# A change to a kernel

A Trainium2 kernel in raw Bass. Each change is traced through the code before it is run; then its result is given, and at the end why.

## The inputs

From the reference program:

~~~python
kernel_name = 'mk_gnn_preln_d1_gnn_r8_b0e3b5'
~~~

The reference program's inputs, by name, type and shape:

~~~text
x: float32 [12500, 128]
src: int32 [212500]
dst: int32 [212500]
edge_attr_64: float32 [212500, 64]
L0_gnn_u: float32 [64, 16]
L0_gnn_W1: float32 [193, 256]
L0_gnn_b1: float32 [256]
L0_gnn_g1: float32 [256]
L0_gnn_be1: float32 [256]
L0_gnn_W2: float32 [385, 385]
L0_gnn_b2: float32 [385]
L0_gnn_g2: float32 [385]
L0_gnn_be2: float32 [385]
L0_gnn_W3: float32 [385, 128]
L0_gnn_b3: float32 [128]
~~~

## The kernel

This version passes the check below. Parts that the changes do not touch are left out, as marked.

~~~python
from contextlib import ExitStack
import concourse.bass as bass
from concourse import mybir
F32, I32, U32, BF16 = mybir.dt.float32, mybir.dt.int32, mybir.dt.uint32, mybir.dt.bfloat16
ALU, ACT, AX = mybir.AluOpType, mybir.ActivationFunctionType, mybir.AxisListType
P = 128
EPS = 1e-5
WIN = 128
GT = 4
GE = GT * P
EA_GROUPS = 4
EA_SLOTS = 3
M_SLOTS = 7
Q_SLOTS = 3
M2_SLOTS = 6
SEL_SLOTS = 3
SG = 3
SPAN = 32
EB = SG * P
HALF = GE // 2
NODE_SLOTS = 3
X_GROUPS = 20
X_FIRST = 8
LEAD = 3
HOT_SLOTS = 3
ROW_SLOTS = 4
SMALLEST = 1e-20
def ceil_div(a, b):
    return -(-a // b)
def build(nc, x, src_main, src_tail, dst_main, dst_tail, dst, ea_main, ea_tail, W1, b1, g1, be1, W2, b2, g2, be2, W3, b3, out):
    N, NF = x.shape
    EF, E = ea_tail.shape[0], dst.shape[0]
    L = W1.shape[1]
    D2 = W2.shape[0]
    assert NF == P and L == 2 * P and D2 == NF + L + 1
    KC = D2 // P
    GF = E // GE
    TAIL = E - GF * GE
    assert 0 < TAIL <= P and src_main.shape[1] == GF * GT and 2 * EF == P
    NG = GF + 1
    TCOLS = GF * GT + 1
    BN_ = 4 * P
    EW = max(TCOLS, 3 * BN_)
    NH = ceil_div(N, P)
    NPAD = max(N + WIN, NH * P, 12628)
    NB = ceil_div(N, BN_)
    XL = 2
    NXL = ceil_div(NB, XL)
    FULL_S = GF // SG
    NS = FULL_S + 1
    assert GF == SG * FULL_S + 1 and GT * SPAN == P
    GC = ceil_div(GT * NS, P)
    EAU = ceil_div(GF, EA_GROUPS)
    assert NH <= P and KC == 3 and NB >= 2
    XG_OVER = 4
    def block_nodes(b):
        return min(BN_, N - b * BN_)
    def tiles_of(b):
        return [(t, b * BN_ + t * P, min(P, N - b * BN_ - t * P)) for t in range(ceil_div(block_nodes(b), P))]
    def halves(b):
        return ceil_div(len(tiles_of(b)), 2)
    def groups_of(s):
        return range(s * SG, min(NG, (s + 1) * SG))
    def tiles_of_set(s):
        return sum(tiles(g) for g in groups_of(s))
    def tiles(g):
        return GT if g < GF else 1
    def rows(g):
        return P if g < GF else TAIL
    SET_NODES = N * SG * GE
    def first_set(b):
        return max(0, b * BN_ * E // SET_NODES - 2)
    def last_set(b):
        return min(NS, ceil_div((b + 1) * BN_ * E, SET_NODES) + 1) if b < NB - 1 else NS
    due = []
    for b in range(NB):
        due.append(max(last_set(b), due[-1] + 5) if due else last_set(b))
    LAST = due[-1] + 10
    PRODUCT_STEP = (8, 9, 11, 12, 14, 15, 17, 18, 20)
    ROW_SET = (4, 7, 7)
# ... lines 81 to 91 left out
    assert len(set(product_at) | set(init_at) | set(odd_at) | set(halves_at)) == (3 * KC + 1 + KC) * NB + len(halves_at)
    assert len(stats_at) == KC * NB and NB <= SPAN and all(init_set[s] == 0 or s < first_set(init_set[s]) + 2 for s in init_set)
    P1_d = nc.dram_tensor("P1_d", (N, L), F32, kind="Internal").ap()
    m_d = nc.dram_tensor("m_d", (NG, P, GT * L), F32, kind="Internal").ap()
    range_d = nc.dram_tensor("range_d", (2 * GC, P), F32, kind="Internal").ap()
    with ExitStack() as ctx:
        def sb(name, shape, dt=F32):
            return ctx.enter_context(nc.sbuf_tensor(name, shape, dt))
        def sem(name):
            return ctx.enter_context(nc.semaphore(name))
# ... lines 102 to 107 left out
        x_all = nodes[:, :].rearrange("p (t f) -> p t f", f=NF)
        hT = [nodes[:, BN_ * b:min(BN_ * b + BN_, NH * P)] for b in range(NB)]
        plane = [sums[:, 0, :], sums[:, 1, :], nodes[:, :]]
        def n1_rows(c, b):
            n, c0 = block_nodes(b), b * BN_
            if c:
                return plane[c][:, c0:c0 + n]
            return sums[:, 0, c0 - BN_:c0 - BN_ + n] if b else spare[:, 0:n]
        taken = [1024 * (M_SLOTS + Q_SLOTS + EA_SLOTS)]
        def early(cols, parts=P):
            a = taken[0]
            taken[0] += cols
            assert taken[0] <= 2 * NPAD
            return flat[0:parts, a:a + cols]
        m_s = [flat[:, 1024 * i:1024 * i + 1024] for i in range(M_SLOTS)]
        q_s = [flat[:, 1024 * (M_SLOTS + i):1024 * (M_SLOTS + i + 1)] for i in range(Q_SLOTS)]
        ea_s = [flat[:, 1024 * (M_SLOTS + Q_SLOTS + i):1024 * (M_SLOTS + Q_SLOTS + i + 1)] for i in range(EA_SLOTS)]
        assert M_SLOTS >= ROW_SLOTS + 2 and ROW_SLOTS * BN_ <= 2048
        p1_s = [m_s[i].rearrange("p (t f) -> p t f", t=4) for i in range(ROW_SLOTS)]
        h_row = [flat[:, 1024 * ROW_SLOTS + BN_ * i:1024 * ROW_SLOTS + BN_ * (i + 1)].rearrange("p (t f) -> p t f", t=4)
                 for i in range(ROW_SLOTS)]
        dst_f = sb("dst_f", [P, TCOLS])
        idx = late[:, 0:TCOLS].bitcast(I32)
# ... lines 131 to 149 left out
        at += P // 2
        assert at <= 1024 * M2_SLOTS + 6 * L and 3 * EW <= 1024 * M2_SLOTS
        late_end = at
        at = 1024 * M2_SLOTS
# ... lines 154 to 170 left out
        o_n = [late[:, BN_ * (3 + i):BN_ * (4 + i)].rearrange("p (t f) -> p t f", t=4) for i in range(NODE_SLOTS)]
        ident = sb("ident", [P, P])
        iota = sb("iota", [P, P])
        ones = sb("ones", [P, P])
# ... lines 175 to 194 left out
        free += [late[:, a:a + GE] for a in range(late_end, late.shape[1] - GE + 1, GE)]
        xg_n = min(len(free), X_GROUPS, GF // 12)
        xg = [free[j].rearrange("p (t f) -> p t f", f=NF) for j in range(xg_n)]
        xg_at = [X_FIRST + j * ((GF - X_FIRST - 2) // xg_n) for j in range(xg_n)]
# ... lines 199 to 207 left out
        win_row = early(3 * NS + 4 + 2 * NB, 1)
        assert max(taken[0], grp_end) <= scratch + (XG_OVER + 1) * GE
        CLEAR = xg_at[min(XG_OVER, xg_n - 1)] + 1
        LOAD, RANGE = CLEAR + 2, CLEAR + 5
        ring = []
        for g in range(NG):
            if g + 2 in xg_no:
                ring.append((True, xg_no[g + 2]))
            ring.append((False, g))
        ring_of = {entry: n for n, entry in enumerate(ring)}
        place_m = {g: ring_of[False, g] % LEAD for g in range(NG)}
        place_T = [ring_of[True, j] % LEAD for j in range(xg_n)]
        TURN = next(g for g in range(RANGE + 2, NG) if place_m[g + 1] == LEAD - 1
                    and not any(h in xg_no for h in range(g - 2, g + 6)))
        SEND, BACK = TURN + 2, TURN + 7
        assert BACK < GF
        rng = sb("rng", [P, 2 * GC])
        slot_no = sb("slot_no", [P, 1])
        off_n = sb("off_n", [P, NS])
        base_i = sb("base_i", [1, NS], I32)
        wide = sb("wide", [1, 1])
        wide_i = sb("wide_i", [1, 1], I32)
        a_col = sb("a_col", [P, 2])
        t_col = sb("t_col", [P, 2])
        pick = sb("pick", [P, 2])
        g1_col, be1_col = sb("g1_col", [P, 2]), sb("be1_col", [P, 2])
        bn_col = sb("bn_col", [P, 6, 2])
        MEAN, VAR, SD, RS, C, INV = range(6)
        cnt_s = sb("cnt_s", [NH, 2, P])
        bn2_st = sb("bn2_st", [P, KC, NB, 6])
        bn2_mv = sb("bn2_mv", [P, KC + 1, 2])
        bn2 = sb("bn2", [P, 4, KC + 1])
        fb_hi, fb_lo, fb_eq = sb("fb_hi", [P, GT]), sb("fb_lo", [P, GT]), sb("fb_eq", [P, GT])
        fb_w, fb_t = sb("fb_w", [P, 1]), sb("fb_t", [P, 1])
        psum = ctx.enter_context(nc.psum_tensor("psum", [P, 8, 512], F32))
        ps_m = [psum[:, i:i + 2, :].rearrange("p a b -> p (a b)") for i in (0, 2, 6)]
        ps_tot, ps_cnt = psum[:, 4, :], psum[:, 5, :]
        ps_fin = psum[:, 0, 0:4].rearrange("p (h v) -> p h v", h=2)
        ps_slot = [psum[:, i, 0:L] for i in range(2)]
        ps_seg = psum[:, 2, 0:2 * WIN]
        ps_bc = psum[:, 3, :]
        ps_odd, ps_bias = psum[:, 6, 0:P], psum[:, 6, 0:KC + 1]
        ps_n = [psum[:, 4 + i, :] for i in range(2)]
        ps_T = psum[:, 7, 0:L]
        s_const = sem("s_const")
        s_w1 = sem("s_w1")
        s_w = sem("s_w")
        s_wp = sem("s_wp")
        s_x = [sem(f"s_x{i}") for i in range(NXL)]
        s_ei = sem("s_ei")
        s_clear, s_grp = sem("s_clear"), sem("s_grp")
        s_idx, s_xg = sem("s_idx"), sem("s_xg")
        s_xmv, s_xsd, s_xr, s_xh, s_xT, s_xTs = (sem(n) for n in ("s_xmv", "s_xsd", "s_xr", "s_xh", "s_xT", "s_xTs"))
        s_ei0 = sem("s_ei0")
        s_v = sem("s_v")
        s_sgn = sem("s_sgn")
        s_lnmv = sem("s_lnmv")
        s_lnsd = sem("s_lnsd")
        s_lnr = sem("s_lnr")
        s_h = sem("s_h")
        s_hT = sem("s_hT")
        s_hTs = sem("s_hTs")
        s_p1m = sem("s_p1m")
        s_p1 = sem("s_p1")
        s_p1w = [sem(f"s_p1w{i}") for i in range(ROW_SLOTS)]
        s_rng, s_rngT, s_rngs, s_rngw, s_rngl = (sem(n) for n in ("s_rng", "s_rngT", "s_rngs", "s_rngw", "s_rngl"))
        s_flag = sem("s_flag")
        s_gat = [sem(f"s_gat{i}") for i in range(M_SLOTS)]
        s_ea = [sem(f"s_ea{i}") for i in range(EA_SLOTS)]
        s_eam = sem("s_eam")
# ... lines 278 to 330 left out
        def row_tiles_dma(eng, dram, sbuf, b, to_sbuf, done):
            n = block_nodes(b)
            full = n // P
            parts = []
            if full:
                parts.append((dram[b * BN_:b * BN_ + full * P, :].rearrange("(t p) f -> p t f", p=P), sbuf[:, 0:full, :]))
            if n % P:
                parts.append((dram[b * BN_ + full * P:b * BN_ + n, :], sbuf[0:n % P, full, :]))
            for d, s in parts:
                eng.dma_start(s if to_sbuf else d, d if to_sbuf else s).then_inc(done, 16)
            return len(parts)
        def row_parts(b):
            n = block_nodes(b)
            return (1 if n // P else 0) + (1 if n % P else 0)
        def windows_free(eng):
            for s in range(M_SLOTS):
                eng.wait_ge(s_mw[s], 16 * len(range(s, NG, M_SLOTS)))
            eng.wait_ge(s_st, NG)
            eng.wait_ge(s_eam, NG)
        def full_and_rest(b):
            tl = tiles_of(b)
            full = sum(1 for q in tl if q[2] == P)
            return ([(0, full, P)] if full else []) + [(q[0], 1, q[2]) for q in tl if q[2] < P]
        def slot_count(b, per, slots=2):
            return 16 * sum(per(i) for i in range(b % slots, b + 1, slots))
        def table_written(eng):
            for b in range(max(0, NB - ROW_SLOTS), NB):
                eng.wait_ge(s_p1w[b % ROW_SLOTS], slot_count(b, row_parts, ROW_SLOTS))
        x_parts = [sum(row_parts(b) for b in range(c * XL, min(NB, c * XL + XL))) for c in range(NXL)]
        W1_LOADS, W_LOADS, COLUMN_LOADS = 6, 6, 10
        @block.sync
        def _(sp):
            for c in range(NXL):
                for b in range(c * XL, min(NB, c * XL + XL)):
                    row_tiles_dma(sp, x, x_all[:, 4 * b:min(4 * b + 4, NH), :], b, True, s_x[c])
                if c == 0:
                    for d, s in [(b1_bc[:, :], b1.partition_broadcast(P)), (W1b_bc[:, :], W1[NF, :].partition_broadcast(P)),
# ... lines 368 to 375 left out
            def load_indices():
                sp.wait_ge(s_ei0, 2)
                sp.dma_start(idx[0:TAIL, TCOLS - 1:], src_tail).then_inc(s_ei, 16)
                sp.dma_start(dst_hi_i[:, 0:TCOLS - 1], dst_main).then_inc(s_ei, 16)
                sp.dma_start(dst_hi_i[0:TAIL, TCOLS - 1:], dst_tail).then_inc(s_ei, 16)
            def load_ranges():
                for c in range(GC):
                    n = min(P, GT * FULL_S - c * P)
                    if n > 0:
                        sp.dma_start(grp_i[0:n, c, :], dst[c * EB * P:(c * P + n) * EB].rearrange("(g e) -> g e", e=EB)).then_inc(s_grp, 16)
                for k in range(GT):
                    row = GT * FULL_S + k
                    end = E if k == GT - 1 else FULL_S * SG * GE + (k + 1) * P
                    sp.dma_start(grp_i[row % P:row % P + 1, row // P, :],
                                 dst[end - EB:end].rearrange("(g e) -> g e", g=1)).then_inc(s_grp, 16)
            def load_ea(u):
                if u >= EA_SLOTS:
                    sp.wait_ge(s_eam, EA_GROUPS * (u - EA_SLOTS + 1))
                a = u * EA_GROUPS * HALF
                n = min(EA_GROUPS * HALF, GF * HALF - a)
                sp.dma_start(ea_s[u % EA_SLOTS][:, 0:n], ea_main[:, a:a + n]).then_inc(s_ea[u % EA_SLOTS], 16)
            for b in range(NB):
                sp.wait_ge(s_p1, b + 1)
                row_tiles_dma(sp, P1_d, p1_s[b % ROW_SLOTS], b, False, s_p1w[b % ROW_SLOTS])
                if b == 0:
                    load_indices()
                    sp.dma_start(ea_t[:, :], ea_tail).then_inc(s_eat, 16)
                for u in range(min(EA_SLOTS, EAU)):
                    if b == min(XL + u, NB - 1):
                        load_ea(u)
            for g in range(NG):
                u = g // EA_GROUPS + 1
                if g % EA_GROUPS == EA_GROUPS - 1 and u + EA_SLOTS - 1 < EAU:
                    load_ea(u + EA_SLOTS - 1)
                sp.wait_ge(s_m, g + 1)
# ... lines 411 to 442 left out
            sp.wait_ge(s_n1s, KC * NB)
            for b in range(min(NODE_SLOTS, NB)):
                row_tiles_dma(sp, x, x_n[b], b, True, s_xn[b])
            for b in range(NB):
# ... lines 447 to 449 left out
                if b + NODE_SLOTS < NB:
                    row_tiles_dma(sp, x, x_n[i], b + NODE_SLOTS, True, s_xn[i])
            for b in range(max(0, NB - NODE_SLOTS), NB):
                sp.wait_ge(s_out[b % NODE_SLOTS], slot_count(b, row_parts, NODE_SLOTS))
        @block.gpsimd
        def _(pool):
            pool.memset(idx[:, TCOLS - 1:], 0).then_inc(s_ei0, 1)
            pool.memset(dst_hi_i[:, TCOLS - 1:], 0).then_inc(s_ei0, 1)
            pool.memset(ident[:, :], 0.0).then_inc(s_const, 1)
            pool.iota(iota[:, :], pattern=[[1, P]], base=0, channel_multiplier=0,
                      allow_small_or_imprecise_dtypes=True).then_inc(s_const, 1)
# ... lines 461 to 465 left out
            pool.wait_ge(s_const, 6)
            pool.affine_select(out=ident[:, :], in_=ident[:, :], compare_op=ALU.not_equal, fill=1.0, base=0,
                               pattern=[[-1, P]], channel_multiplier=1).then_inc(s_const, 1)
            pool.wait_ge(s_idx, 16)
# ... lines 470 to 500 left out
            def scale(b):
                n, c0 = block_nodes(b), b * BN_
                pool.wait_ge(s_scale, b + 1)
                v = sums[:, :, c0:c0 + n]
                pool.tensor_tensor(v, v, scale_bc[:, 0:n].unsqueeze(1).to_broadcast([P, 2, n]), ALU.mult).then_inc(s_n0, 1)
# ... lines 506 to 524 left out
                                       dst_f[:, s * SG * GT:s * SG * GT + n].unsqueeze(2).to_broadcast([P, n, SPAN]),
                                       iota[:, 0:SPAN].unsqueeze(1).to_broadcast([P, n, SPAN]), ALU.subtract).then_inc(s_diff, 1)
            with pool.Else():
                pool.wait_ge(s_B, 1)
                for b in range(NB):
                    scale(b)
        @block.scalar
        def _(act):
            act.dma_start(idx[:, 0:TCOLS - 1], src_main).then_inc(s_idx, 16)
            with nc.allow_non_contiguous_dma(reason="a few hundred parameters, once"):
                for v, c in ((g2, g2c), (be2, be2c), (b2, b2c), (W2[NF, :], W2bc)):
                    act.dma_start(c[:, 0:KC], v[0:KC * P].rearrange("(c p) -> p c", p=P)).then_inc(s_wp, 16)
                    act.dma_start(c[:, KC:], v[KC * P:].partition_broadcast(P)).then_inc(s_wp, 16)
                for v, c in ((g1, g1_col), (be1, be1_col)):
                    act.dma_start(c[:, :], v.rearrange("(h p) -> p h", p=P)).then_inc(s_wp, 16)
            act.wait_ge(s_const, 7)
            def chunk_tiles(c):
                return 4 * XL * c, min(4 * NB, 4 * XL * (c + 1))
            def ln_sqrt(c):
                a, z = chunk_tiles(c)
                act.wait_ge(s_lnmv, c + 1)
                act.activation(ln_r[:, a:z], ln_mv[:, a:z, 1], ACT.Sqrt, bias=eps[:, 0:1]).then_inc(s_lnsd, 1)
            def h_rows(b):
                if b >= ROW_SLOTS:
                    act.wait_ge(s_hT, b - ROW_SLOTS + 1)
                for t, a, r in tiles_of(b):
                    i = 4 * b + t
                    ins = act.activation(h_row[b % ROW_SLOTS][0:r, t, :], x_all[0:r, i, :], ACT.Relu,
                                         bias=ln_b[0:r, i:i + 1], scale=ln_r[0:r, i:i + 1])
                ins.then_inc(s_h, 1)
            def hT_copy(b):
                n = block_nodes(b)
                act.wait_ge(s_hT, b + 1)
                act.activation(hT[b][:, 0:n], psum[:, 6 + b % 2, 0:n], ACT.Copy).then_inc(s_hTs, 1)
            for c in range(min(2, NXL)):
                ln_sqrt(c)
            for b in range(NB):
                c = b // XL
                if b % XL == 0:
                    act.wait_ge(s_lnr, c + 1)
                h_rows(b)
                if b >= 1:
                    hT_copy(b - 1)
                if b % XL == XL - 1 and c + 2 < NXL:
                    ln_sqrt(c + 2)
            hT_copy(NB - 1)
            for g in range(NG):
                r, w = rows(g), tiles(g) * L
                act.wait_ge(s_m, g + 1)
                if g >= Q_SLOTS:
                    act.wait_ge(s_st, g - Q_SLOTS + 1)
                act.activation(q_s[g % Q_SLOTS][0:r, 0:w], m_s[g % M_SLOTS][0:r, 0:w], ACT.Square).then_inc(s_q, 1)
                if g + 8 in xg_no:
                    j = xg_no[g + 8]
                    act.wait_ge(s_xmv, j + 1)
                    act.activation(xg_r[:, 4 * j:4 * j + 4], xg_mv[:, 4 * j:4 * j + 4, 1], ACT.Sqrt,
                                   bias=eps[:, 0:1]).then_inc(s_xsd, 1)
                if g + 7 in xg_no:
                    j = xg_no[g + 7]
                    act.wait_ge(s_xr, j + 1)
                    for k in range(GT):
                        ins = act.activation(xg[j][:, k, :], xg[j][:, k, :], ACT.Relu,
                                             bias=xg_b[:, 4 * j + k:4 * j + k + 1], scale=xg_r[:, 4 * j + k:4 * j + k + 1])
                    ins.then_inc(s_xh, 1)
                if g + 4 in xg_no:
                    j = xg_no[g + 4]
                    act.wait_ge(s_xT, j + 1)
                    act.activation(xg[j][:, :, :], ps_m[place_T[j]][:, 0:GE].rearrange("p (t e) -> p t e", t=GT),
                                   ACT.Copy).then_inc(s_xTs, 1)
            act.wait_ge(s_var, 1)
            act.activation(bn_col[:, SD, :], bn_col[:, VAR, :], ACT.Sqrt, bias=eps[:, 0:1]).then_inc(s_sd, 1)
            def init_block(b):
                n, c0 = block_nodes(b), b * BN_
                act.wait_ge(s_empty, b + 1)
                act.wait_ge(s_tcol, 1)
                for h in range(2):
                    ins = act.activation(sums[:, h, c0:c0 + n], ps_bc[:, 0:n], ACT.Copy, scale=t_col[:, h:h + 1])
                ins.then_inc(s_init, 1)
            def scale_rows(b):
                n = block_nodes(b)
                act.wait_ge(s_inv, sum(halves(i) for i in range(b + 1)))
                if b:
                    act.wait_ge(s_n0, b)
                act.activation(scale_bc[:, 0:n], ps_bc[:, 0:n], ACT.Copy).then_inc(s_scale, 1)
            def node_rows(b, c):
                n, c0 = block_nodes(b), b * BN_
                act.wait_ge(s_n1, KC * b + (KC if c else 1))
                if c:
                    act.wait_ge(s_oddacc, b + 1)
                act.wait_ge(s_b2, 1)
                act.activation(n1_rows(c, b), ps_n[(KC * b + c) % 2][:, 0:n], ACT.Identity, bias=b2c[:, c:c + 1]).then_inc(s_n1s, 1)
            def copy_odd():
                act.wait_ge(s_oddacc, NB)
                act.activation(odd_row[:, :], ps_odd, ACT.Copy).then_inc(s_oddrow, 1)
            windows_free(act)
            act.wait_ge(s_cnt, NG)
# ... lines 621 to 623 left out
            with act.If_eq(flag, 0):
                def place_slots(s):
                    if s >= 2:
                        act.wait_ge(s_place, s - 1)
                    act.activation(dist[:, s % 2, :], iota[:, 0:WIN], ACT.Abs, bias=off_n[:, s:s + 1]).then_inc(s_dist, 1)
                    act.wait_ge(s_dist, s + 1)
                    if s >= 3:
                        act.wait_ge(s_seg, s - 2)
                    act.activation(place[:, s % 3, :], dist[:, s % 2, :], ACT.Relu,
                                   bias=ones[:, 0:1], scale=-1.0).then_inc(s_place, 1)
                def select_slots(s):
                    v = sel[:, s % SEL_SLOTS, 0:tiles_of_set(s), :]
                    act.wait_ge(s_diff, s + 1)
                    act.activation(v, v, ACT.Abs).then_inc(s_far, 1)
                    act.wait_ge(s_far, s + 1)
                    act.activation(v, v, ACT.Relu, bias=ones[:, 0:1], scale=-1.0).then_inc(s_sel, 1)
                select_slots(0)
                place_slots(0)
                for s in range(LAST):
# ... lines 643 to 651 left out
                    if s < NS:
                        act.wait_ge(s_l1, groups_of(s)[-1] + 1)
                        if s >= 2:
                            act.wait_ge(s_seg, s - 1)
                        act.activation(slot_s[:, s % 2, :], ps_slot[s % 2], ACT.Copy).then_inc(s_slot, 1)
                copy_odd()
            with act.Else():
# ... lines 659 to 670 left out
            for b in range(NB):
                n, half = block_nodes(b), 2 * P if b == 0 else BN_
                for a in range(0, n, half):
                    for c in range(KC):
                        v = n1_rows(c, b)[:, a:min(n, a + half)]
                        ins = act.activation(v, v, ACT.Relu, bias=bn2[:, 3, c:c + 1], scale=bn2[:, 2, c:c + 1])
                    ins.then_inc(s_r2, 1)
# ... lines 678 to 682 left out
        def _(dve):
            steps = [0]
            def step(ins):
                steps[0] += 1
                ins.then_inc(s_v, 1)
                dve.wait_ge(s_v, steps[0])
            dve.wait_ge(s_const, 7)
            def ln_stats(c):
                lo, hi = c * XL, min(NB, c * XL + XL)
                dve.wait_ge(s_x[c], 16 * x_parts[c])
                tl = [(4 * b + t, r) for b in range(lo, hi) for t, _, r in tiles_of(b)]
                for i, r in tl:
                    ins = dve.bn_stats(ln_st[0:r, i, :], x_all[0:r, i, :])
                step(ins)
                for i, r in tl:
                    ins = dve.bn_aggr(ln_mv[0:r, i, :], ln_st[0:r, i, :])
                ins.then_inc(s_lnmv, 1)
            def ln_scale(c):
                a, z = 4 * XL * c, min(4 * NB, 4 * XL * (c + 1))
                dve.wait_ge(s_lnsd, c + 1)
                step(dve.reciprocal(ln_r[:, a:z], ln_r[:, a:z]))
                dve.scalar_tensor_tensor(ln_b[:, a:z], ln_mv[:, a:z, 0], -1.0, ln_r[:, a:z],
                                         ALU.mult, ALU.mult).then_inc(s_lnr, 1)
            dve.memset(ln_mv[:, :, :], 0.0)
            step(dve.memset(odd_col[:, :, :], 0.0))
            ln_stats(0)
            dve.wait_ge(s_w1, 16 * W1_LOADS)
            step(dve.tensor_scalar(sgn[:, :], g1_bc[:, :], 0.0, 2.0, ALU.is_ge, ALU.mult))
# ... lines 711 to 715 left out
            def table_rows(b):
                dve.wait_ge(s_p1m, b + 1)
                if b >= ROW_SLOTS:
                    dve.wait_ge(s_p1w[b % ROW_SLOTS], slot_count(b - ROW_SLOTS, row_parts, ROW_SLOTS))
                for t, _, r in tiles_of(b):
                    if t % 2 == 0:
                        n2 = min(2, len(tiles_of(b)) - t)
                        if all(q[2] == P for q in tiles_of(b)[t:t + n2]):
                            parts = [(t, n2, P)]
                        else:
                            parts = [(q[0], 1, q[2]) for q in tiles_of(b)[t:t + n2]]
                        for t0, m, rr in parts:
                            ins = dve.tensor_tensor(
                                p1_s[b % ROW_SLOTS][0:rr, t0:t0 + m, :],
                                ps_m[b % 2][0:rr, t0 * L:(t0 + m) * L].rearrange("p (t f) -> p t f", f=L),
                                b1_bc[0:rr, :].unsqueeze(1).to_broadcast([rr, m, L]), ALU.add)
                ins.then_inc(s_p1, 1)
            def split_destinations():
                dve.wait_ge(s_ei, 48)
                dve.tensor_copy(dst_f[:, :], dst_hi_i[:, :])
                step(dve.tensor_scalar(dst_lo_i[:, :], dst_hi_i[:, :], P - 1, None, ALU.bitwise_and))
                step(dve.tensor_scalar(dst_hi_i[:, :], dst_hi_i[:, :], P.bit_length() - 1, None,
                                       ALU.logical_shift_right))
                dve.tensor_copy(dst_hi, dst_hi_i[:, :])
                step(dve.tensor_copy(dst_lo, dst_lo_i[:, :]))
            def clear_ranges():
                dve.memset(grp_i, 0).then_inc(s_clear, 1)
            def group_destinations():
                dve.wait_ge(s_grp, 16 * (ceil_div(GT * FULL_S, P) + GT))
                step(dve.tensor_copy(grp_f, grp_i))
            def group_range():
                step(dve.tensor_reduce(rng[:, 0:GC], grp_f, AX.X, ALU.min))
                dve.tensor_reduce(rng[:, GC:], grp_f, AX.X, ALU.max).then_inc(s_rng, 1)
            def node_bias():
                dve.wait_ge(s_w, 16 * W_LOADS)
                dve.wait_ge(s_wp, 16 * COLUMN_LOADS)
                dve.scalar_tensor_tensor(b2c[:, :], W2bc[:, :], bcol[:, 0:1], b2c[:, :], ALU.mult, ALU.add).then_inc(s_sgn, 1)
                dve.scalar_tensor_tensor(g1_col[:, :], g1_col[:, :], -1.0, g1_col[:, :], ALU.mult, ALU.max).then_inc(s_abs, 1)
            ln_scale(0)
            for c in range(1, min(4, NXL)):
                ln_stats(c)
                if c == 1:
                    ln_scale(c)
            beside = [node_bias, split_destinations]
            for b in range(NB):
                c = b // XL
                table_rows(b)
                if b % XL == XL - 1:
                    if c + 2 < NXL:
                        ln_scale(c + 2)
                    if c + 4 < NXL:
                        ln_stats(c + 4)
                elif c >= 1 and beside:
                    beside.pop(0)()
            for piece in beside:
                piece()
            def turned_ranges():
                dve.wait_ge(s_rngT, 1)
                dve.tensor_copy(rngT[:, :], psum[0:2 * GC, 7, 0:P]).then_inc(s_rngs, 1)
            def windows_of_groups():
                dve.wait_ge(s_rngl, 32)
                dve.wait_ge(s_slotno, GT)
                low, high = rng_row[:, 0:GT * NS], rng_row[:, GC * P:GC * P + GT * NS]
                win_low, win_high, most = win_row[:, 0:NS], win_row[:, NS:2 * NS], win_row[:, 3 * NS:3 * NS + 4]
                step(dve.tensor_reduce(win_low, low.rearrange("p (s k) -> p s k", k=GT), AX.X, ALU.min))
                dve.tensor_copy(base_i[:, :], win_low)
                step(dve.tensor_reduce(win_high, high.rearrange("p (s k) -> p s k", k=GT), AX.X, ALU.max))
                step(dve.tensor_tensor(high, high, low, ALU.subtract))
                step(dve.tensor_tensor(win_high, win_high, win_low, ALU.subtract))
                step(dve.tensor_reduce(most[:, 0:1], high, AX.X, ALU.max))
                step(dve.tensor_reduce(most[:, 1:2], win_high, AX.X, ALU.max))
                order = win_row[:, 3 * NS + 4:3 * NS + 4 + 2 * NB]
                step(dve.memset(order, -1.0))
                for b in range(NB):
                    if last_set(b) < NS:
                        f = last_set(b)
                        dve.tensor_scalar(order[:, b:b + 1], win_low[:, f:f + 1], -1.0, float(BN_ * (b + 1)), ALU.mult, ALU.add)
                    if first_set(b):
                        f = first_set(b) - 1
                        dve.tensor_scalar(order[:, NB + b:NB + b + 1], win_low[:, f:f + 1], float(WIN - BN_ * b), None, ALU.add)
                step(dve.tensor_tensor(win_high[:, 0:NS - 1], win_low[:, 0:NS - 1], win_low[:, 1:NS], ALU.subtract))
                step(dve.tensor_reduce(most[:, 2:3], win_high[:, 0:NS - 1], AX.X, ALU.max))
                step(dve.tensor_reduce(most[:, 3:4], order, AX.X, ALU.max))
                step(dve.tensor_scalar(most[:, 2:4], most[:, 2:4], 0.5, None, ALU.is_ge))
                step(dve.tensor_scalar(most[:, 0:1], most[:, 0:1], float(SPAN), None, ALU.is_ge))
                step(dve.tensor_scalar(most[:, 1:2], most[:, 1:2], float(WIN), None, ALU.is_ge))
                step(dve.tensor_reduce(wide[:, :], most, AX.X, ALU.max))
                dve.tensor_copy(wide_i[:, :], wide[:, :])
                step(dve.tensor_reduce(win_bc, base_bc[:, 0:GT * NS].rearrange("p (s k) -> p s k", k=GT), AX.X, ALU.min))
                base4 = base_bc[:, 0:GT * NS].rearrange("p (s k) -> p s k", k=GT)
                for k in range(GT):
# ... lines 807 to 818 left out
            def one_hot(g):
                if g >= HOT_SLOTS:
                    dve.wait_ge(s_cnt, g - HOT_SLOTS + 1)
                r = rows(g)
                for k in range(tiles(g)):
                    j = GT * g + k
                    dve.tensor_scalar(hot_hi[0:r, g % HOT_SLOTS, k, 0:NH], iota_b[0:r, 0:NH], dst_hi[0:r, j:j + 1], None, ALU.is_equal)
                    ins = dve.tensor_scalar(hot_lo[0:r, g % HOT_SLOTS, k, :], iota_b[0:r, :], dst_lo[0:r, j:j + 1], None, ALU.is_equal)
                ins.then_inc(s_hot, 1)
            def gathered_stats(j):
                dve.wait_ge(s_xg, 16 * GT * xg_n)
                for k in range(GT):
                    ins = dve.bn_stats(xg_st[:, k, :], xg[j][:, k, :])
                step(ins)
                for k in range(GT):
                    ins = dve.bn_aggr(xg_mv[:, 4 * j + k, :], xg_st[:, k, :])
                ins.then_inc(s_xmv, 1)
            def gathered_scale(j):
                r = xg_r[:, 4 * j:4 * j + 4]
                dve.wait_ge(s_xsd, j + 1)
                step(dve.reciprocal(r, r))
                dve.scalar_tensor_tensor(xg_b[:, 4 * j:4 * j + 4], xg_mv[:, 4 * j:4 * j + 4, 0], -1.0, r,
                                         ALU.mult, ALU.mult).then_inc(s_xr, 1)
            def gathered_before(g):
                return 16 * sum(tiles(i) for i in range(g % M_SLOTS, g + 1, M_SLOTS) if i not in xg_no)
# ... lines 844 to 864 left out
            dve.wait_ge(s_cnt, NG)
            step(dve.tensor_scalar(cnt_s[:, 1, :], ps_cnt[0:NH, 0:P], 1.0, None, ALU.max))
            dve.tensor_scalar(cnt_s[:, 0, :], ps_cnt[0:NH, 0:P], 0.5, None, ALU.is_lt)
            dve.reciprocal(cnt_s[:, 1, :], cnt_s[:, 1, :]).then_inc(s_cnts, 1)
# ... lines 869 to 875 left out
            step(dve.tensor_tensor(var, ps_fin[:, :, 1], var, ALU.subtract))
            dve.tensor_scalar(var, var, 0.0, None, ALU.max).then_inc(s_var, 1)
            dve.wait_ge(s_sd, 1)
            step(dve.reciprocal(rs, sd))
            step(dve.tensor_tensor(a_col[:, :], g1_col[:, :], rs, ALU.mult))
            step(dve.tensor_tensor(c, a_col[:, :], mean, ALU.mult))
            step(dve.tensor_tensor(c, be1_col[:, :], c, ALU.subtract))
            step(dve.tensor_scalar(a_col[:, :], a_col[:, :], SMALLEST, None, ALU.max))
            step(dve.reciprocal(inv, a_col[:, :]))
            dve.scalar_tensor_tensor(t_col[:, :], c, -1.0, inv, ALU.mult, ALU.mult).then_inc(s_tcol, 1)
            dve.wait_ge(s_tcol, 1)
            for h in range(2):
                dve.tensor_scalar(diag[:, h, :], ident[:, :], t_col[:, h:h + 1], None, ALU.mult).then_inc(s_diag, 1)
            dve.wait_ge(s_T, 1)
            flag = dve.alloc_register("wide_dve")
            dve.load(flag, wide_i[0:1, 0:1])
            def clip(slot, r, nt):
                v = slot[0:r, 0:nt * L].rearrange("p (k f) -> p k f", f=L)
                return dve.tensor_tensor(v, v, ps_T[0:r, :].unsqueeze(1).to_broadcast([r, nt, L]), ALU.max)
            def columns():
                for h in range(2):
                    ins = dve.tensor_scalar(W2s[:, 1 + h, :], W2s[:, 1 + h, :], a_col[:, h:h + 1], None, ALU.mult)
                ins.then_inc(s_w2, 1)
                dve.wait_ge(s_w2, 1)
                dve.tensor_copy(odd_col[:, :, SPAN - 1:SPAN], W2s[:, :, KC * P:]).then_inc(s_oddw, 1)
            def shift_bias():
                windows_free(dve)
                dve.memset(sums[:, :, N:max(N + WIN, NH * P)], 0.0).then_inc(s_pad, 1)
                dve.wait_ge(s_pad, 1)
                dve.wait_ge(s_biasm, 1)
                dve.tensor_tensor(b2c[:, :], b2c[:, :], ps_bias, ALU.subtract).then_inc(s_b2, 1)
            def statistics(b, c):
                n, c0 = block_nodes(b), b * BN_
                dve.wait_ge(s_n1s, KC * b + c + 1)
                dve.bn_stats(bn2_st[:, c, b, :], n1_rows(c, b)).then_inc(s_bst, 1)
            def aggregate():
                dve.wait_ge(s_bst, KC * NB)
                for c in range(KC):
                    dve.bn_aggr(bn2_mv[:, c, :], bn2_st[:, c, :, :].rearrange("p b s -> p (b s)"))
            with dve.If_eq(flag, 0):
                def add_window(s):
                    at = dve.value_load(base_i[0:1, s:s + 1], min_val=0, max_val=N - 1)
                    dve.wait_ge(s_init, 1 + max(b for b in range(NB) if first_set(b) <= s))
                    dve.wait_ge(s_seg, s + 1)
                    if s:
                        dve.wait_ge(s_add, s)
                    win = sums[:, :, bass.ds(at, WIN)]
                    dve.tensor_tensor(win, win, ps_seg.rearrange("p (h w) -> p h w", h=2), ALU.add).then_inc(s_add, 1)
                for g in range(SG * LAST):
# ... lines 925 to 930 left out
                    if g == 4:
                        shift_bias()
                    if g % SG == 0 and 2 <= g // SG <= NS + 1:
                        add_window(g // SG - 2)
                    if g in stats_at:
                        statistics(*stats_at[g])
                aggregate()
            with dve.Else():
                def group(g, r, nt, first):
# ... lines 940 to 950 left out
                    with dve.Fori(0, NH) as w:
# ... lines 952 to 962 left out
                        win = sums[:, :, bass.ds(w * P, P)]
                        dve.tensor_tensor(win, win, psum[:, 0, 0:2 * P].rearrange("p (h w) -> p h w", h=2),
                                          ALU.add).then_inc(fb_add, 1)
                        dve.wait_ge(fb_add, i + 1)
# ... lines 967 to 985 left out
            dve.wait_ge(s_oddm, 1)
            step(dve.tensor_scalar(odd_sum[:, 2:4], psum[:, 3, 0:2], 1.0 / N, None, ALU.mult))
            dve.tensor_tensor(bn2_mv[:, KC, 0:1], odd_sum[:, 2:3], b2c[:, KC:], ALU.add)
            step(dve.tensor_tensor(odd_sum[:, 2:3], odd_sum[:, 2:3], odd_sum[:, 2:3], ALU.mult))
            step(dve.tensor_tensor(odd_sum[:, 3:4], odd_sum[:, 3:4], odd_sum[:, 2:3], ALU.subtract))
            dve.tensor_scalar(bn2_mv[:, KC, 1:2], odd_sum[:, 3:4], 0.0, None, ALU.max).then_inc(s_v2, 1)
            dve.wait_ge(s_sd2, 1)
            step(dve.reciprocal(bn2[:, 1, :], bn2[:, 0, :]))
            step(dve.tensor_tensor(bn2[:, 2, :], g2c[:, :], bn2[:, 1, :], ALU.mult))
            step(dve.tensor_tensor(bn2[:, 3, :], bn2[:, 2, :], bn2_mv[:, :, 0], ALU.mult))
            dve.tensor_tensor(bn2[:, 3, :], be2c[:, :], bn2[:, 3, :], ALU.subtract).then_inc(s_c2, 1)
            dve.wait_ge(s_oddr, 2)
            for b in range(NB):
                i = b % NODE_SLOTS
                dve.wait_ge(s_n2, b + 1)
                if b >= NODE_SLOTS:
                    dve.wait_ge(s_out[i], slot_count(b - NODE_SLOTS, row_parts, NODE_SLOTS))
                for t, _, r in tiles_of(b):
                    ins = dve.scalar_tensor_tensor(o_n[i][0:r, t, :], W3o_bc[0:r, :], odd[0:r, SPAN * t + b:SPAN * t + b + 1],
                                                   psum[0:r, b % 4, t * P:(t + 1) * P], ALU.mult, ALU.add)
                ins.then_inc(s_oterm, 1)
                dve.wait_ge(s_oterm, b + 1)
                for t0, m, r in full_and_rest(b):
                    v = o_n[i][0:r, t0:t0 + m, :]
                    ins = dve.tensor_tensor(v, v, b3_bc[0:r, :].unsqueeze(1).to_broadcast([r, m, NF]), ALU.add)
                ins.then_inc(s_bias, 1)
                dve.wait_ge(s_bias, b + 1)
                dve.wait_ge(s_xn[i], slot_count(b, row_parts, NODE_SLOTS))
                for t0, m, r in full_and_rest(b):
                    v = o_n[i][0:r, t0:t0 + m, :]
                    ins = dve.scalar_tensor_tensor(v, v, 0.0, x_n[i][0:r, t0:t0 + m, :], ALU.max, ALU.add)
                ins.then_inc(s_o, 1)
        @block.tensor
        def _(pe):
            pe.wait_ge(s_const, 7)
            pe.wait_ge(s_sgn, 1)
            def turn(b):
                pe.wait_ge(s_h, b + 1)
                if b >= 2:
                    pe.wait_ge(s_hTs, b - 1)
                for t, _, r in tiles_of(b):
                    ins = pe.transpose(psum[:, 6 + b % 2, t * P:t * P + r], h_row[b % ROW_SLOTS][0:r, t, :], ident[0:r, 0:r])
                ins.then_inc(s_hT, 1)
            def table(b):
                pe.wait_ge(s_hTs, b + 1)
                if b >= 2:
                    pe.wait_ge(s_p1, b - 1)
                for t, _, r in tiles_of(b):
                    ins = pe.matmul(ps_m[b % 2][0:r, t * L:(t + 1) * L], hT[b][:, t * P:t * P + r], W1a[:, :],
                                    start=True, stop=True)
                ins.then_inc(s_p1m, 1)
            for b in range(NB):
                turn(b)
                if b >= 1:
                    table(b - 1)
            table(NB - 1)
            pe.wait_ge(s_p1, NB)
            def stats(g):
                pe.wait_ge(s_q, g + 1)
                r, m, q = rows(g), m_s[g % M_SLOTS], q_s[g % Q_SLOTS]
                last = GF - 1
                if g < GF:
                    pe.matmul(ps_tot[0:32, :], ones[:, 0:32], m[:, 0:2 * L], start=(g == 0), stop=False, skip_group_check=True)
                    pe.matmul(ps_tot[32:64, :], ones[:, 0:32], m[:, 2 * L:], start=(g == 0), stop=(g == last), skip_group_check=True)
                    pe.matmul(ps_tot[64:96, :], ones[:, 0:32], q[:, 0:2 * L], start=(g == 0), stop=False, skip_group_check=True)
                    ins = pe.matmul(ps_tot[96:128, :], ones[:, 0:32], q[:, 2 * L:], start=(g == 0), stop=(g == last), skip_group_check=True)
                else:
                    pe.matmul(ps_tot[0:32, 0:L], ones[0:r, 0:32], m[0:r, 0:L], start=False, stop=True, skip_group_check=True)
                    ins = pe.matmul(ps_tot[64:96, 0:L], ones[0:r, 0:32], q[0:r, 0:L], start=False, stop=True, skip_group_check=True)
                ins.then_inc(s_st, 1)
            def counts(g):
                pe.wait_ge(s_hot, g + 1)
                r = rows(g)
                for k in range(tiles(g)):
                    ins = pe.matmul(ps_cnt[0:NH, 0:P], hot_hi[0:r, g % HOT_SLOTS, k, 0:NH], hot_lo[0:r, g % HOT_SLOTS, k, :],
                                    start=(g == 0 and k == 0), stop=(g == NG - 1), skip_group_check=True)
                ins.then_inc(s_cnt, 1)
            def buffer_free(entry):
                if ring_of[entry] >= LEAD:
                    gathered, i = ring[ring_of[entry] - LEAD]
                    pe.wait_ge(s_xTs if gathered else s_m, i + 1)
            def turn_gathered(j):
                buffer_free((True, j))
                pe.wait_ge(s_xh, j + 1)
                for k in range(GT):
                    ins = pe.transpose(ps_m[place_T[j]][:, k * P:(k + 1) * P], xg[j][:, k, :], ident[:, :])
                ins.then_inc(s_xT, 1)
            pe.wait_ge(s_hTs, NB)
            pe.wait_ge(s_sgn, 2)
            for g in range(NG):
# ... lines 1076 to 1081 left out
                if g < GF:
# ... lines 1083 to 1087 left out
                    for k in (0, 2, 1, 3):
                        lo, a = EF * (k // 2), (k % 2) * P
                        ins = pe.matmul(ps_m[place_m[g]][:, k * L:(k + 1) * L], ea[lo:lo + EF, a:a + P], W1c[lo:lo + EF, :],
                                        start=True, stop=g not in xg_no, skip_group_check=True)
                        if g in xg_no and k >= 2:
                            for i in (k - 2, k):
                                ins = pe.matmul(ps_m[place_m[g]][:, i * L:(i + 1) * L], xg[xg_no[g]][:, i, :], W1a[:, :],
# ... lines 1095 to 1103 left out
                if g == TURN:
                    pe.wait_ge(s_rng, 1)
                    buffer_free((False, g + 1))
                    pe.transpose(psum[0:2 * GC, 7, 0:P], rng[:, :], ident[:, :]).then_inc(s_rngT, 1)
            counts(NG - 2)
            stats(NG - 3)
# ... lines 1110 to 1124 left out
            def window(nt, r, slot, sel_k, width, bank_ap, done):
                for k in range(nt):
                    for h in range(2):
                        ins = pe.matmul(bank_ap[:, h * width:(h + 1) * width],
                                        slot[0:r, k * L + h * P:k * L + (h + 1) * P], sel_k(k)[0:r, :],
                                        start=(k == 0 and h == 0), stop=(k == nt - 1), skip_group_check=True)
                ins.then_inc(done, 1)
            def node_bias():
                pe.wait_ge(s_w2, 1)
                for c in range(KC + 1):
                    for h in range(2):
                        w = W2s[:, 1 + h, c * P:(c + 1) * P] if c < KC else W2s[:, 1 + h, KC * P:].to_broadcast([P, P])
                        ins = pe.matmul(ps_bias[:, c:c + 1], w, t_col[:, h:h + 1], start=(h == 0), stop=(h == 1))
                ins.then_inc(s_biasm, 1)
            def spread(row, b, t0, nt):
                for t, _, r in tiles_of(b)[t0:t0 + nt]:
                    ins = pe.matmul(ps_bc[:, t * P:t * P + r], ident[0:NH, 4 * b + t:4 * b + t + 1].to_broadcast([NH, P]),
                                    row[:, 0:r], start=True, stop=True)
                return ins
            def empty_nodes(b, scaled):
                pe.wait_ge(s_cnts, 1)
                if b:
                    pe.wait_ge(s_init, b)
                if scaled:
                    pe.wait_ge(s_scale, scaled)
                spread(cnt_s[:, 0, :], b, 0, 4).then_inc(s_empty, 1)
            def inverse_counts(b, h, started):
                pe.wait_ge(s_init, started)
                if b:
                    pe.wait_ge(s_scale, b)
                spread(cnt_s[:, 1, :], b, 2 * h, 2).then_inc(s_inv, 1)
            def odd_rows(b, k):
                pe.wait_ge(s_oddw, 1)
                pe.wait_ge(s_b2, 1)
                if k:
                    pe.wait_ge(s_n0, b + 1)
                v = (nodes, plane[0], plane[1])[k]
                for t, a, r in tiles_of(b):
                    ins = pe.matmul(ps_odd[t * SPAN:(t + 1) * SPAN, 0:r], odd_col[:, k, SPAN - 1 - b:2 * SPAN - 1 - b],
                                    v[:, a:a + r], start=(b == 0 and k == 0), stop=(b == NB - 1 and k == KC - 1),
                                    skip_group_check=True)
                if k == KC - 1:
                    ins.then_inc(s_oddacc, 1)
            def product(b, u):
                n, c0, c, k = block_nodes(b), b * BN_, u // KC, u % KC
                unit = KC * b + c
                if k == 0 and unit >= 2:
                    pe.wait_ge(s_n1s, unit - 1)
                if u == 1:
                    pe.wait_ge(s_n0, b + 1)
                v = (nodes, plane[0], plane[1])[k]
                ins = pe.matmul(ps_n[unit % 2][:, 0:n], W2s[:, k, c * P:(c + 1) * P], v[:, c0:c0 + n], start=(k == 0), stop=(k == 2))
                if k == 2:
                    ins.then_inc(s_n1, 1)
# ... lines 1179 to 1181 left out
            with pe.If_eq(flag, 0):
                def slot_sums(g):
# ... lines 1184 to 1190 left out
                    for k in range(tiles(g)):
                        j = k if g < GF else GT - 1
                        last = g == groups_of(s)[-1] or (g == GF - 1 and k < GT - 1)
                        ins = pe.matmul(ps_slot[s % 2][j * SPAN:(j + 1) * SPAN, :], sel[0:r, s % SEL_SLOTS, i * GT + k, :],
                                        m2_s[g % M2_SLOTS][0:r, k * L:(k + 1) * L], start=(i == 0), stop=last,
                                        skip_group_check=True)
                    ins.then_inc(s_l1, 1)
                def node_sums(s):
                    pe.wait_ge(s_slot, s + 1)
                    pe.wait_ge(s_place, s + 1)
                    if s:
                        pe.wait_ge(s_add, s)
                    for h in range(2):
                        ins = pe.matmul(ps_seg[:, h * WIN:(h + 1) * WIN], slot_s[:, s % 2, h * P:(h + 1) * P],
                                        place[:, s % 3, :], start=True, stop=True)
                    ins.then_inc(s_seg, 1)
                for g in range(SG * LAST):
                    if g < NG:
                        slot_sums(g)
                    if g == 2:
                        node_bias()
                    if g % SG == 1 and 0 < g // SG <= NS:
                        node_sums(g // SG - 1)
                    if g in init_at:
# ... lines 1215 to 1221 left out
            with pe.Else():
# ... lines 1223 to 1225 left out
                with pe.Fori(0, GF) as g:
                    with pe.Fori(0, NH) as w:
                        pe.wait_ge(fb_s, g * NH + w + 1)
                        window(GT, P, fb_m_s, lambda k: fb_sel[:, k, :], P, psum[:, 0, :], fb_pe)
                with pe.Fori(0, NH) as w:
                    pe.wait_ge(fb_s, w + (GF * NH + 1))
                    window(1, TAIL, fb_m_s, lambda k: fb_sel[:, k, :], P, psum[:, 0, :], fb_pe)
                for b in range(NB):
                    for h in range(halves(b)):
# ... lines 1235 to 1240 left out
            pe.wait_ge(s_n1s, KC * NB)
            pe.transpose(ps_n[0][:, 0:P], odd_row[:, :], ident[:, :]).then_inc(s_oddT, 1)
            pe.wait_ge(s_odd, 1)
            pe.matmul(psum[:, 3, 0:2], ones[:, :], odd_sum[:, 0:2], start=True, stop=True).then_inc(s_oddm, 1)
            pe.wait_ge(s_n1s, KC * NB)
            for b in range(NB):
# ... lines 1247 to 1256 left out
def kernel(x, src, dst, edge_attr_64, L0_gnn_u, L0_gnn_W1, L0_gnn_b1, L0_gnn_g1, L0_gnn_be1, L0_gnn_W2,
# ... lines 1258 to 1263 left out
    def spread(v):
        whole = full // (SG * GE) * (SG * GE)
        w = v[:whole].reshape((-1, GT, SG, P) + v.shape[1:]).swapaxes(1, 2).reshape((whole,) + v.shape[1:])
        return np.concatenate([w, v[whole:full]])
    def columns(v):
        return np.ascontiguousarray(spread(v).reshape(-1, P).T), np.ascontiguousarray(v[full:].reshape(-1, 1))
# ... lines 1270 to 1283 left out
    aps = {k: nc.dram_tensor(f"in_{k}", v.shape, mybir.dt.from_np(v.dtype), kind="ExternalInput").ap()
           for k, v in arrays.items()}
    o = nc.dram_tensor("out", arrays["x"].shape, F32, kind="ExternalOutput").ap()
# ... lines 1287 to 1290 left out
~~~

## The check

Each version is built for the chip and then run in the instruction-level simulator with its race detector on. The run must end, and the outputs must be finite and agree with the reference within bounds. A version can fail by a data race, a semaphore race, a deadlock, NaN or inf, wrong values, a read of memory that it has not written, or a refusal by the build. The simulator fills memory that was never written with NaN and refuses most reads of bytes that still belong to an earlier tile.

## Change 1, to the kernel above

~~~diff
--- before.py
+++ after.py
@@ -22,6 +22,7 @@
 X_GROUPS = 20
 X_FIRST = 8
 LEAD = 3
+TURN_SLOTS = 4
 HOT_SLOTS = 3
 ROW_SLOTS = 4
 SMALLEST = 1e-20
@@ -241,6 +242,7 @@
         fb_w, fb_t = sb("fb_w", [P, 1]), sb("fb_t", [P, 1])
         psum = ctx.enter_context(nc.psum_tensor("psum", [P, 8, 512], F32))
         ps_m = [psum[:, i:i + 2, :].rearrange("p a b -> p (a b)") for i in (0, 2, 6)]
+        ps_turn = [psum[:, i, :] for i in (6, 7, 4, 5)]
         ps_tot, ps_cnt = psum[:, 4, :], psum[:, 5, :]
         ps_fin = psum[:, 0, 0:4].rearrange("p (h v) -> p h v", h=2)
         ps_slot = [psum[:, i, 0:L] for i in range(2)]
@@ -555,7 +557,7 @@
             def hT_copy(b):
                 n = block_nodes(b)
                 act.wait_ge(s_hT, b + 1)
-                act.activation(hT[b][:, 0:n], psum[:, 6 + b % 2, 0:n], ACT.Copy).then_inc(s_hTs, 1)
+                act.activation(hT[b][:, 0:n], ps_turn[b % TURN_SLOTS][:, 0:n], ACT.Copy).then_inc(s_hTs, 1)
             for c in range(min(2, NXL)):
                 ln_sqrt(c)
             for b in range(NB):
@@ -563,11 +565,14 @@
                 if b % XL == 0:
                     act.wait_ge(s_lnr, c + 1)
                 h_rows(b)
-                if b >= 1:
-                    hT_copy(b - 1)
-                if b % XL == XL - 1 and c + 2 < NXL:
-                    ln_sqrt(c + 2)
-            hT_copy(NB - 1)
+                if b >= 2:
+                    hT_copy(b - 2)
+                if b == 0 and NXL > 2:
+                    ln_sqrt(2)
+                if b % XL == XL - 1 and c + 3 < NXL:
+                    ln_sqrt(c + 3)
+            for b in range(NB - 2, NB):
+                hT_copy(b)
             for g in range(NG):
                 r, w = rows(g), tiles(g) * L
                 act.wait_ge(s_m, g + 1)
@@ -752,19 +757,21 @@
                 dve.scalar_tensor_tensor(b2c[:, :], W2bc[:, :], bcol[:, 0:1], b2c[:, :], ALU.mult, ALU.add).then_inc(s_sgn, 1)
                 dve.scalar_tensor_tensor(g1_col[:, :], g1_col[:, :], -1.0, g1_col[:, :], ALU.mult, ALU.max).then_inc(s_abs, 1)
             ln_scale(0)
-            for c in range(1, min(4, NXL)):
+            for c in range(1, min(5, NXL)):
                 ln_stats(c)
                 if c == 1:
                     ln_scale(c)
+            if NXL > 2:
+                ln_scale(2)
             beside = [node_bias, split_destinations]
             for b in range(NB):
                 c = b // XL
                 table_rows(b)
                 if b % XL == XL - 1:
-                    if c + 2 < NXL:
-                        ln_scale(c + 2)
-                    if c + 4 < NXL:
-                        ln_stats(c + 4)
+                    if c + 3 < NXL:
+                        ln_scale(c + 3)
+                    if c + 5 < NXL:
+                        ln_stats(c + 5)
                 elif c >= 1 and beside:
                     beside.pop(0)()
             for piece in beside:
@@ -1021,10 +1028,10 @@
             pe.wait_ge(s_sgn, 1)
             def turn(b):
                 pe.wait_ge(s_h, b + 1)
-                if b >= 2:
-                    pe.wait_ge(s_hTs, b - 1)
+                if b >= TURN_SLOTS:
+                    pe.wait_ge(s_hTs, b - TURN_SLOTS + 1)
                 for t, _, r in tiles_of(b):
-                    ins = pe.transpose(psum[:, 6 + b % 2, t * P:t * P + r], h_row[b % ROW_SLOTS][0:r, t, :], ident[0:r, 0:r])
+                    ins = pe.transpose(ps_turn[b % TURN_SLOTS][:, t * P:t * P + r], h_row[b % ROW_SLOTS][0:r, t, :], ident[0:r, 0:r])
                 ins.then_inc(s_hT, 1)
             def table(b):
                 pe.wait_ge(s_hTs, b + 1)
@@ -1036,9 +1043,10 @@
                 ins.then_inc(s_p1m, 1)
             for b in range(NB):
                 turn(b)
-                if b >= 1:
-                    table(b - 1)
-            table(NB - 1)
+                if b >= 3:
+                    table(b - 3)
+            for b in range(max(0, NB - 3), NB):
+                table(b)
             pe.wait_ge(s_p1, NB)
             def stats(g):
                 pe.wait_ge(s_q, g + 1)
~~~

### Trace

1. Hunks in order.
- `TURN_SLOTS = 4`: a new constant.
- `ps_turn`: views of PSUM banks 6, 7, 4, 5. Banks 4 and 5 are also `ps_tot`, `ps_cnt` and later `ps_n`.
- `hT_copy`: reads `ps_turn[b % TURN_SLOTS]` and increments s_hTs.
- ACT loop: copies lag two blocks. `ln_sqrt(2)` moves to b=0, `ln_sqrt(c + 3)` runs at odd b, and the last two copies follow the loop.
- DVE: stats 0..4 and scales 0..2 run before the table loop, then `ln_scale(c + 3)` and `ln_stats(c + 5)`.
- `turn`: four-slot wait and new banks.
- PE loop: `table` lags three blocks, with the tail written as a loop.

2. Names and sizes. `ps_turn[i]` is [128, 512] fp32, one 2 KiB bank. A block has at most four tiles, so `t * P:t * P + r` ends at 512 at most. ACT reading PSUM fp32 and writing SBUF is allowed, and a transpose writes PSUM. `ps_turn` is defined in `build` before the engine blocks use it, and no SBUF is added. The pad constant 12628 suggests NB near 25 and NXL near 13, used below only as an example.

3. PSUM slot reuse: can turn(4) overwrite bank 6 before block 0 is copied out? `pe.wait_ge(s_hTs, b - TURN_SLOTS + 1)` at b=4 asks for 1, which is hT_copy(0). At b=5 it asks for 2, at b=12 for 9, and at b=24 for 21, meaning copy 20, whose slot is 0 as is 24's. Increments come from ACT alone, in order b=0,1,2,..., because the loop copies b-2 and the tail copies NB-2 and NB-1. Turns 0 to 3 use four different banks. Within a bank, copy b waits `s_hT, b + 1`, so PE and ACT never meet there.

4. Do banks 4 and 5 collide with another early user? The printed PE code before the edge loop writes only `ps_turn` and `ps_m[b % 2]`, the latter being banks 0..3. `ps_m[2]` (banks 6, 7), `ps_tot` and `ps_cnt` start in the g loop, after `pe.wait_ge(s_hTs, NB)`. All copies out of 4 and 5 have completed by then. DVE reads `ps_cnt` only after `s_cnt, NG`. Lines 711 to 715 on DVE are not printed.

5. Leftover accumulation state in banks 4 and 5: might the transposes leave written-bits set that spoil the sums? stats(0) uses `start=(g == 0)` separately for each of the quadrants 0:32, 32:64, 64:96 and 96:128, and the column span is the whole bank. counts(0) starts with `g == 0 and k == 0` over 0:NH. The Trainium skill's PSUM page states that such a first matmul clears the bits over its bank and written quadrants and overwrites. Old transpose data therefore cannot be added in.

6. `h_row` reuse. h_rows(b) waits `s_hT, b - ROW_SLOTS + 1`: at b=4 it needs 1, so transpose 0 has finished reading slot 0. PE's extra run-ahead only brings turns earlier. `hT[b]` shares columns with `x_all` block b. The copy of b waits for turn b, which waits for s_h b+1, so ACT's read of x is complete. DVE's stats read x earlier still, through s_lnmv, s_lnsd, s_lnr and then h_rows. No stats read can trail a copy of the same block.

7. Coverage of the chunk work. ACT square roots: 0, 1, then 2 at b=0, then 3 at b=1, 4 at b=3, 5 at b=5. With NXL=13 the last is c+3=12 at c=9, b=19. DVE stats: 0, 1, 2, 3, 4, then 5 at b=1, 6 at b=3, up to 12 at b=15. Scales: 0, 1, 2, then 3 at b=1, 4 at b=3, up to 12 at b=19. Each sequence rises by one, so the counted values of s_lnmv, s_lnsd and s_lnr each name the right chunk. Each of these semaphores has one producing engine.

8. Start-up deadlock? DVE's `ln_scale(2)` waits for s_lnsd 3. ACT reaches `ln_sqrt(2)` after h_rows(0), which needs s_lnr 1 from ln_scale(0), already issued. `ln_sqrt(2)` needs s_lnmv 3, from ln_stats(2), also ahead of ln_scale(2) on DVE. h_rows(0) has no slot wait. PE is not involved, so this piece ends.

9. First table: PE does turns 0,1,2,3 and then table(0). turn(3) needs s_h 4. ACT b=1 runs `ln_sqrt(3)`, which needs s_lnmv 4, available before the DVE loop. b=2 needs s_lnr 2, also issued before it; its copy 0 needs only turn 0. Then h_rows(3) runs, copy 1, and `ln_sqrt(4)`, needing s_lnmv 5, covered by `range(1, min(5, NXL))`. table(0) then needs s_hTs 1, and DVE table_rows(0) is met.

10. Middle trips, the tight ones. ACT b=4 needs s_lnr 3: ln_scale(2), before the DVE loop. PE turn(4) then permits table(1), and DVE b=1 does table_rows(1), ln_scale(3) (needs s_lnsd 4, ACT b=1) and ln_stats(5). ACT b=5 ends with `ln_sqrt(5)`, needing s_lnmv 6 from that DVE b=1. That DVE trip needs only turn(4), table(1) and copy(1), all supplied before ACT b=5 ends. ACT b=6 needs s_lnr 4, from DVE b=1 as well. DVE b=3 needs table(3), hence turn(6) and h_rows(6). h_rows(6) sits behind ln_sqrt(5), already satisfied, so there is no loop back. In general, for odd b, table_rows(b) needs h_rows(b+3), which lies after ln_sqrt((b+7)/2), whose stats come from DVE trip b-2. Its s_lnr value, (b+5)/2, also comes from trip b-2. The chain always points backward.

11. PE against DVE and SP. table(b) waits s_p1 b-1, freeing `ps_m[b % 2]` from table_rows(b-2). PE reaches table(b) after turn(b+3), which needs s_h b+4 and s_hTs b. Copy b-1 occurs at ACT trip b+1, before h_rows(b+3). table_rows(4) waits for SP's write of block 0, which SP issues after s_p1 1. `load_ea` for u below EA_SLOTS has no ACT or PE wait. `node_bias` and `split_destinations` keep their even-b positions and wait for loads and pool memsets; SP issues the index loads behind s_p1 1, which table_rows(0) gives earlier on DVE.

12. The end, with NB=25. PE b=24: turn(24) needs s_h 25 and s_hTs 21, then table(21), then the tail 22, 23, 24. ACT trip 24 does h_rows(24), waiting s_hT 21, then copy 22, then copies 23 and 24, waiting s_hT 24 and 25. PE supplies those by turns 23 and 24, before its tail tables wait s_hTs 23, 24 and 25. All s_hTs increments reach NB, so the edge loop is entered.

13. DVE same-engine dependencies after the move: ln_scale(2) reads `ln_r` through s_lnsd 3. `ln_mv` chunk 2 completion reaches it through s_lnmv and ACT. Its reciprocal is stepped on s_v before the next read. The interposed ln_stats(3) and (4) write other chunk columns. s_v still counts one per `step`, because `steps[0]` follows issue order.

14. Weighing. No fault was found in the printed lines. The riskiest new access is the transposes into banks 4 and 5, closed by `pe.wait_ge(s_hTs, NB)` and the `start=(g == 0)` matmuls. The deeper lag is closed by the chain of step 10. What remains is unseen lines, such as 711 to 715 and the pool's gather waits. The forecast is a pass.

Verdict before the run: it passes the check (chance of passing: 90 in 100).

### Result

The version passed the check.

## Why change 1 passed

A near version deadlocked:

~~~text
DeadlockException: Deadlock detected!
simulate(): machine quiescent with 18 timeline(s) still parked — deadlock:
  core 0 I-12762: parked on SemWait { wait: SyncWait { sync_type: semaphore, id: 137, ant_name: Some("s_p1m"), wait_mode: sem_ge_imm, wait_value: Some(2), wait_reg: None }, receive_overhead_ns: 7 }
  core 0 I-22441: parked on SemWait { wait: SyncWait { sync_type: semaphore, id: 134, ant_name: Some("s_h"), wait_mode: sem_ge_imm, wait_value: Some(5), wait_reg: None }, receive_overhead_ns: 12 }
[cut]
~~~

From that version to this one:

~~~diff
--- before.py
+++ after.py
@@ -758,5 +758,5 @@
                 dve.scalar_tensor_tensor(g1_col[:, :], g1_col[:, :], -1.0, g1_col[:, :], ALU.mult, ALU.max).then_inc(s_abs, 1)
             ln_scale(0)
-            for c in range(1, min(4, NXL)):
+            for c in range(1, min(5, NXL)):
                 ln_stats(c)
                 if c == 1:
@@ -771,6 +771,6 @@
                     if c + 3 < NXL:
                         ln_scale(c + 3)
-                    if c + 4 < NXL:
-                        ln_stats(c + 4)
+                    if c + 5 < NXL:
+                        ln_stats(c + 5)
                 elif c >= 1 and beside:
                     beside.pop(0)()
~~~

The easiest place to break is the ring ACT, DVE, PE. The rule is in the code: each engine runs its queue in order, so `ln_sqrt(k)` on ACT must depend only on an `ln_stats(k)` that DVE reaches without needing a later `h_rows`.

ACT trip 3 ends with `ln_sqrt(c + 3)` = `ln_sqrt(4)`, needing s_lnmv 5. Here `for c in range(1, min(5, NXL))` runs `ln_stats(4)` before the DVE loop. Later, for odd b from 3, `table_rows(b)` needs `h_rows(b+3)`, which follows `ln_sqrt((b+7)/2)`. Its statistics come from `ln_stats(c + 5)` in DVE trip b-2, so the chain points back.

The near version stopped at `ln_stats(3)` before the loop and ran `ln_stats(c + 4)`, so `ln_stats(4)` stood in DVE trip 1, behind `table_rows(1)`. That waits for s_p1m 2, the parked wait of I-12762. `table(1)` follows `turn(4)` on PE, which waits for s_h 5, the parked wait of I-22441. `h_rows(4)` on ACT follows `ln_sqrt(4)`, which waits for s_lnmv 5; that third wait is likely among the cut lines.

Before the change, ACT trip 3 asked only for `ln_sqrt(3)`, whose statistics ran before the loop, and `table` lagged one block.

The trace in hindsight. The forecast was right. Step 10 decided it, with step 9: `ln_sqrt(4)` is covered by `range(1, min(5, NXL))`, and for odd b from 3 the statistics come from DVE trip b-2. Recounting both chains gives the same numbers, and the near run shows the hang when that supply comes one chunk, that is two trips, later.

Step 14 names banks 4 and 5 as the riskiest access, while the near run broke in the lag that it names second.

Step 2 inferred NB and NXL from a constant; no argument rests on the exact values. Steps 4 and 14 left lines 711 to 715 open, and the pass settles that doubt for the simulator. The bank reuse was not run on a chip.

To carry over. When a change lets one engine run more blocks ahead in a ring of in-order queues, recount for every wait which loop trip of the producing engine supplies it, and check that this trip does not itself need the waiting engine's next block. One cure, used here on DVE, is to let the work done before the loop grow by the same distance.
